# A change to a kernel

A Trainium2 kernel in raw Bass. Each change is traced through the code before it is run; then its result is given, and at the end why.

## The inputs

From the reference program:

~~~python
kernel_name = 'mk_prb_d1_jaxref_r8_c2dca7'
_drawn_inputs = setup_inputs
def setup_inputs(seed: int=0):
    np.random.seed(seed)
    _w = jnp.asarray
    def _L0_attn_setup():
        import math
        import jax, jax.numpy as jnp
        import numpy as np
        B, S, D, H = (1, 256, 256, 16)
        HD = D // H
        SCALE = HD ** (-0.5)
        EPS = 1e-05
        def _layernorm(y, w, b):
            mu = jnp.mean(y, -1, keepdims=True)
            var = jnp.mean((y - mu) ** 2, -1, keepdims=True)
            return (y - mu) * jax.lax.rsqrt(var + EPS) * w + b
        key = jax.random.key(seed)
        ks = jax.random.split(key, 8)
        std = D ** (-0.5)
        return {'x': jax.random.normal(ks[0], (B, S, D), jnp.float32), 'wq': jax.random.normal(ks[1], (D, D), jnp.float32) * std, 'wk': jax.random.normal(ks[2], (D, D), jnp.float32) * std, 'wv': jax.random.normal(ks[3], (D, D), jnp.float32) * std, 'wg': jax.random.normal(ks[4], (D, D), jnp.float32) * std, 'wo': jax.random.normal(ks[5], (D, D), jnp.float32) * std, 'ln_w': jnp.ones((D,), jnp.float32), 'ln_b': jnp.zeros((D,), jnp.float32)}
    _L0_attn_in = _L0_attn_setup()
    def _L0_ffn_setup():
        import jax, jax.numpy as jnp
        import numpy as np
        B, S, H = (1, 64, 256)
        I = 192
        E = 32
        K = 4
        SCALE = 1.8
        key = jax.random.key(seed)
        ks = jax.random.split(key, 9)
        init = lambda k, shape: jax.random.normal(k, shape, jnp.float32) * (1.0 / np.sqrt(shape[-1]))
        return {'x': jax.random.normal(ks[0], (B, S, H), jnp.float32), 'router_w': init(ks[1], (E, H)), 'router_b': jnp.zeros((E,), jnp.float32), 'gate_w': init(ks[2], (E, I, H)), 'up_w': init(ks[3], (E, I, H)), 'down_w': init(ks[4], (E, H, I)), 'shared_gate_w': init(ks[5], (I, H)), 'shared_up_w': init(ks[6], (I, H)), 'shared_down_w': init(ks[7], (H, I))}
    _L0_ffn_in = _L0_ffn_setup()
    _d = {'L0_attn_x': _L0_attn_in['x'], 'L0_attn_wq': _L0_attn_in['wq'], 'L0_attn_wk': _L0_attn_in['wk'], 'L0_attn_wv': _L0_attn_in['wv'], 'L0_attn_wg': _L0_attn_in['wg'], 'L0_attn_wo': _L0_attn_in['wo'], 'L0_attn_ln_w': _L0_attn_in['ln_w'], 'L0_attn_ln_b': _L0_attn_in['ln_b'], 'L0_ffn_router_w': _L0_ffn_in['router_w'], 'L0_ffn_router_b': _L0_ffn_in['router_b'], 'L0_ffn_gate_w': _L0_ffn_in['gate_w'], 'L0_ffn_up_w': _L0_ffn_in['up_w'], 'L0_ffn_down_w': _L0_ffn_in['down_w'], 'L0_ffn_shared_gate_w': _L0_ffn_in['shared_gate_w'], 'L0_ffn_shared_up_w': _L0_ffn_in['shared_up_w'], 'L0_ffn_shared_down_w': _L0_ffn_in['shared_down_w']}
    _x0 = _d['L0_attn_x']
    _d['L0_attn_x'] = jax.random.normal(jax.random.fold_in(jax.random.key(seed), 1), (2, 512, 256), dtype=_x0.dtype)
    del _x0
    return _d
def setup_inputs(seed=0):
    import zlib
    import numpy as np
    out = dict(_drawn_inputs(seed))
    spreads = {'L0_attn_ln_w': (1.0, 0.2), 'L0_attn_ln_b': (0.0, 0.1), 'L0_ffn_router_b': (0.0, 0.1)}
    factors = {}
    for name, (base, spread) in spreads.items():
        noise = np.random.default_rng([zlib.crc32(name.encode()), seed]).standard_normal(out[name].shape)
        drawn = base * np.exp(spread * noise) if base else spread * noise
        out[name] = jnp.asarray(drawn.astype(out[name].dtype))
    for name, factor in factors.items():
        out[name] = (out[name] * factor).astype(out[name].dtype)
    return out
~~~

## The kernel

This version passes the check below. Parts that the changes do not touch are left out, as marked.

~~~python
from contextlib import ExitStack
import numpy as np
import concourse.bass as bass
from concourse import mybir
F32 = mybir.dt.float32
BF16 = mybir.dt.bfloat16
U32 = mybir.dt.uint32
I32 = mybir.dt.int32
ALU = mybir.AluOpType
ACT = mybir.ActivationFunctionType
AX_X = mybir.AxisListType.X
P = 128
BATCH, SEQ, D = 2, 512, 256
TOK = BATCH * SEQ
NT = TOK // P
CPB = SEQ // P
KT = D // P
# ... lines 18 to 21 left out
E, TOPK, I = 32, 4, 192
I2 = I - P
RSCALE = 1.8
ROWS = TOK * TOPK
NA = NT * TOPK
MB = 3 * P
XW = KT * MB + D
EW = XW + P
PAIRS = E // 2
# ... lines 31 to 34 left out
SUB = 32
SUBS = P // SUB
OW = XW + D
SW = XW + D
GROUPS = NT // 2
HEAD = ((0,), (1,), (2, 3), (4, 5), (6, 7))
# ... lines 41 to 49 stand in the diff
HOT_STEPS = {(3, "y"): 5, (4, "z"): 6, (4, "rows"): 2, (5, "tok"): 1, (5, "qk"): 2, (5, "vg"): 11}
HOT_PARTS = 2
DVE_ROWS = {n: (0, 1, 2, 3) for n in range(5)} | {5: (2, 3)}
PE_TILES = (5, 6, 7)
PE_ROWS = tuple((n, k) for n in PE_TILES for k in range(TOPK) if k not in DVE_ROWS.get(n, ()))
WARM_UP = 17
CT = 32
C_ID = 0
C_PM = C_ID + P
C_BM = C_PM + 2
# ... lines 60 to 69 left out
C_END = C_ED + E
# ... lines 71 to 73 left out
def constants():
# ... lines 75 to 97 left out
    decay = np.zeros((P, H, P))
    for s in range(H):
# ... lines 100 to 117 stand in the diff
SEQ_Y = result_order()
Y_AT = {b: k for k, b in enumerate(SEQ_Y)}
SENT = [sum(k % YRING == w for k in range(len(SEQ_Y))) for w in range(YRING)]
X_ORDER = [b for b in SEQ_X if b[0] == "O" or b[1] % 2 == 0]
X_AT = {b: k for k, b in enumerate(X_ORDER)}
def build(nc, x, consts, decay, w_router, w_qkvg, w_out, lnwb, rbias, w_exp, w_late, w_ovf2, w_shared, xn_rows, xnt_rows, y_rows, out):
    with ExitStack() as ctx:
        def sb(name, shape, dt=F32):
            return ctx.enter_context(nc.sbuf_tensor(name, shape, dt))
# ... lines 127 to 146 left out
        x_sb = sb("x_sb", [P, NT, D])
        cst = sb("cst", [P, C_END])
# ... lines 149 to 173 left out
        base = early(E)
# ... lines 175 to 224 left out
        zT = early(KT * P)
        xg_mem = sb("xg_mem", [P, RING * D])
# ... lines 227 to 254 stand in the diff
        back = w_early[:, 0:NA * D].rearrange("p (t k d) -> p t k d", t=NT, k=TOPK)
        bank = [ctx.enter_context(nc.psum_tensor(f"bank{i}", [P, 512], F32)) for i in range(8)]
# ... lines 257 to 264 stand in the diff
        c2_in = sem("c2_in")
        r_in = sem("r_in")
# ... lines 267 to 292 left out
        ytok_sb = sem("ytok_sb")
# ... lines 294 to 304 left out
        sadd_sb = sem("sadd_sb")
        sc_ps = sem("sc_ps")
        sc_sb = sem("sc_sb")
# ... lines 308 to 320 left out
        we_in = [sem(f"we_in{p}") for p in range(PAIRS)]
        wo_in = [sem(f"wo_in{j}") for j in range(STATIC_O)]
# ... lines 323 to 340 left out
        xt_sb = sem("xt_sb")
        gu_ps = sem("gu_ps")
        sil_sb = sem("sil_sb")
        h_sb = sem("h_sb")
        dn_ps = sem("dn_ps")
        ys_sb = sem("ys_sb")
        sent = [sem(f"sent{i}") for i in range(YRING)]
        ow_sb = sem("ow_sb")
        og_ps = sem("og_ps")
        osil_sb = sem("osil_sb")
# ... lines 351 to 359 left out
        l_xb = sem("l_xb")
# ... lines 361 to 366 left out
        l_y = sem("l_y")
# ... lines 368 to 380 left out
        def need(eng, semaphore, value):
            if not isinstance(value, int) or value > 0:
                eng.wait_ge(semaphore, value)
        def landed_with(p):
            return p // BATCH_IN * BATCH_IN + BATCH_IN - 1 if p < EARLY else p
        def later_rounds(eng, body):
            eng.wait_ge(eid_sb, 16)
            rounds = eng.value_load(eid_row[0:1, P:P + 1], min_val=0, max_val=MAX_O - STATIC_O)
            with eng.If(rounds > 0):
                with eng.Fori(0, MAX_O - STATIC_O) as q:
# ... lines 391 to 397 stand in the diff
        @block.sync
        def _(sp):
            def tokens_in(u):
                s = slice(HEAD[u][0], HEAD[u][-1] + 1)
                sp.dma_start(x_sb[:, s, :], x_v[:, s, :]).then_inc(x_in[u], 16)
# ... lines 403 to 409 left out
            sp.dma_start(cst[:, C_BM:C_END], consts[:, C_BM:C_END]).then_inc(c2_in, 16)
# ... lines 411 to 413 left out
            for half in range(2):
                s = slice(half * NT // 2, (half + 1) * NT // 2)
                sp.wait_ge(xn_done, (half + 1) * NT // 2)
# ... lines 417 to 423 left out
            def overflow_in(experts, signal):
                for j, e in enumerate(experts):
                    sp.dma_start(o_mem[I2:P, j * OW + XW:(j + 1) * OW], w_ovf2[bass.ds(e * I2, I2), :]).then_inc(signal, 16)
# ... lines 427 to 447 left out
            for j in range(STATIC_O):
                experts = overflow_experts(SUBS * j)
                if j == 0:
                    sp.wait_ge(we_in[PAIRS - 1], 16)
# ... lines 452 to 455 left out
                if j == 0:
                    sp.dma_start(ws_mem[:, :], w_shared).then_inc(ws_in, 16)
            sp.wait_ge(xt_ps, len(X_ORDER))
            sp.dma_start(xg_mem[:, :], xnt_rows).then_inc(xnt_in, 16)
            def later(q):
# ... lines 461 to 467 left out
            for t in range(NT):
                sp.dma_start(back[:, t], y_v[t]).then_inc(back_in[t], 16)
            for t in range(NT):
                if t in PE_TILES:
                    sp.wait_ge(sadd_sb, t + 1)
                else:
                    sp.wait_ge(tot_sb[t], 1)
                sp.dma_start(out_v[:, t, :], x_sb[:, t, :]).then_inc(out_done, 16)
            sp.wait_ge(out_done, 16 * NT)
        @block.scalar
        def _(act):
            act.dma_start(cst[:, 0:C_BM], consts[:, 0:C_BM]).then_inc(c_in, 16)
# ... lines 480 to 488 left out
            def take_queries_keys(t):
# ... lines 490 to 492 left out
                for par in range(2):
                    nc.scalar.activation(qeo[:, t % 2, par * KT * P:(par + 1) * KT * P], ps_qk[:, 0:KT * P], ACT.Copy,
                                         scale=cst[:, C_PM + par:C_PM + par + 1]).then_inc(q_ready, 1)
                nc.scalar.copy(qk[:, t % 2, :], ps_qk[:, :]).then_inc(qk_sb, 1)
            def take_logits_transposed():
                act.wait_ge(lgT_ps, 1)
                nc.scalar.copy(lgT[:, :], ps_vg[:, 0:2 * P]).then_inc(lgT_sb, 1)
# ... lines 500 to 513 left out
            def take_values_gate(t):
                act.wait_ge(vg_ps, t + 1)
                nc.scalar.copy(v[:, t % 2, :], ps_vg[:, 0:D]).then_inc(vg_sb, 1)
                if t >= 3:
                    act.wait_ge(z_sb, t - 2)
                nc.scalar.activation(gate[:, t % 3, :], ps_vg[:, D:2 * D], ACT.Silu).then_inc(vg_sb, 1)
            def take_transposed(t):
                act.wait_ge(trb_ps, t + 1)
                nc.scalar.copy(zT[:, :], ps_po[:, D:2 * D]).then_inc(trb_sb, 1)
            def take_outputs(t):
                act.wait_ge(y_ps, t + 1)
                nc.scalar.copy(yT[:, :], ps_y[:, 0:D]).then_inc(yt_sb, 1)
            def take_output_tokens(t):
                act.wait_ge(yt_ps, t + 1)
                nc.scalar.copy(ytok[:, t % 2, :], ps_y[:, D:2 * D]).then_inc(ytok_sb, 1)
            def normalise_output(t):
                act.wait_ge(nm_sb, t + 1)
                if t >= 2:
                    act.wait_ge(z_sb, t - 1)
                nc.scalar.activation(yn[:, t % 2, :], ytok[:, t % 2, :], ACT.Identity, scale=yrstd[:, t % 2:t % 2 + 1],
# ... lines 534 to 554 stand in the diff
            def copy_static(b, j):
                need(act, od_ps, b)
# ... lines 557 to 563 stand in the diff
                                act.wait_ge(eid_sb, 16)
                                act.wait_ge(o_ps, NT)
                                for p in range(PAIRS):
# ... lines 567 to 596 stand in the diff
            take_values_gate(0)
            for t in range(NT - 1):
# ... lines 599 to 626 left out
            take_pair_tokens(0)
            take_output_tokens(NT - 2)
            gate_unit(0)
            normalise_output(NT - 3)
# ... lines 631 to 652 stand in the diff
            def diagonals(n):
                for i, (m, k) in enumerate(PE_ROWS):
# ... lines 655 to 663 stand in the diff
        def _(pool):
            steps = [0]
# ... lines 666 to 681 left out
            def gate_output(t):
# ... lines 683 to 690 left out
                nc.gpsimd.tensor_tensor(z[:, t % 2, :], z1[:, :], gate[:, t % 3, :], ALU.mult).then_inc(z_sb, 1)
# ... lines 692 to 710 left out
            def scatter(k):
                pool.wait_ge(ys_sb, k + 1)
# ... lines 713 to 739 left out
            nc.gpsimd.tensor_copy(lt_bf[:, :], cst[:, C_LT:C_LT + P]).then_inc(pool_cst, 1)
# ... lines 741 to 769 left out
            def later(q):
# ... lines 771 to 775 left out
                pool.wait_ge(l_y, q + 1)
# ... lines 777 to 785 left out
        def _(dve):
# ... lines 787 to 852 left out
            def mark_choices():
                by_k = chosen[:, :, :].rearrange("p (t k) e -> p t k e", k=TOPK)
                step(nc.vector.tensor_tensor(mask_half[:, :, :, :], by_k[:, :, 0:2], by_k[:, :, 2:4], ALU.add))
                nc.vector.tensor_tensor(mask[:, :, :], mask_half[:, :, 0], mask_half[:, :, 1], ALU.add).then_inc(mask_sb, 1)
# ... lines 857 to 905 left out
            def code_blocks(half):
                a = slice(half * NA // 2, (half + 1) * NA // 2)
                dve.wait_ge(blk_sb, 1)
                nc.vector.tensor_tensor(blk_code[:, a, 0:NB], blk_hot[:, a, :],
                                        cst[:, C_TK + a.start:C_TK + a.stop].unsqueeze(2).broadcast_to([P, NA // 2, NB]),
                                        ALU.mult).then_inc(hot_sb, 1)
            def take_inverse():
                dve.wait_ge(inv_ps, 1)
                nc.vector.tensor_copy(inv[:, :], ps_qk[:, 0:2 * NB]).then_inc(inv_sb, 1)
# ... lines 915 to 931 left out
            def decay_scores(t, r):
# ... lines 933 to 935 left out
                nc.vector.tensor_tensor(st[:, 4 * r * P:4 * (r + 1) * P], ps_s[r][:, :],
                                        dec[:, 4 * r * P:4 * (r + 1) * P], ALU.mult).then_inc(sc_sb, 1)
            def decay_keys(t):
# ... lines 939 to 941 left out
                nc.vector.tensor_tensor(ktok[:, :].rearrange("p (h d) -> p h d", h=H),
                                        ps_po[:, 0:D].rearrange("p (h d) -> p h d", h=H),
                                        cst[:, C_KD:C_KD + H].unsqueeze(2).broadcast_to([P, H, HD]),
                                        ALU.mult).then_inc(kt_sb, 1)
            def update_state(t):
                dve.wait_ge(pr_ps, states_before(t) + 1)
                first = t % CPB == 0
                to = state if first else pmask
# ... lines 950 to 961 left out
            def add_residual(t):
                dve.wait_ge(o_ps, t + 1)
                nc.vector.tensor_tensor(x_sb[:, t, :], x_sb[:, t, :], ps_po[:, D:2 * D], ALU.add).then_inc(res_sb, 1)
            def gate_output(t):
# ... lines 966 to 971 left out
                nc.vector.tensor_tensor(z[:, t % 2, :], z1[:, :], gate[:, t % 3, :], ALU.mult).then_inc(z_sb, 1)
            def output_moments(t):
                dve.wait_ge(ytok_sb, t + 1)
                step(nc.vector.bn_stats(ystats[:, :], ytok[:, t % 2, :]))
                step(nc.vector.bn_aggr(ymv[:, t % 2, :], ystats[:, :]))
                nc.vector.tensor_scalar(yvar[:, t % 2:t % 2 + 1], ymv[:, t % 2, 1:2], EPS, None, ALU.add)
# ... lines 978 to 1003 stand in the diff
                    gate_output(NT - 3)
                    output_moments(NT - 1)
                    gate_output(NT - 2)
# ... lines 1007 to 1027 stand in the diff
                        update_state(t - 1)
                    if t == T_INVERT and r == 3:
# ... lines 1030 to 1077 left out
                    code_blocks(0)
                if t == T_RANK - 1:
# ... lines 1080 to 1086 stand in the diff
                    dve.wait_ge(sent[w], 16 * SENT[w])
                nc.vector.tensor_copy(gidx[:, 0:1], codes[:, bass.ds(E + STATIC_O + q, 1), 0])
                nc.vector.tensor_copy(sidx[:, 0:1], codes[:, bass.ds(E + STATIC_O + q, 1), 1]).then_inc(l_idx, 1)
# ... lines 1090 to 1096 stand in the diff
            dve.sem_inc(l_end, 1)
            def shared_hidden(i):
                dve.wait_ge(ssil_sb, 2 * (i + 1))
                need(dve, sdn_ps, 2 * (i - 1))
                nc.vector.tensor_tensor(hSA[:, i % 2, :], silSA, ps_sa[i % 2][:, 2 * P:4 * P], ALU.mult).then_inc(sh_sb, 1)
                for j in range(2):
                    half, c = slice(j * I2, (j + 1) * I2), slice(j * P, (j + 1) * P)
                    nc.vector.tensor_tensor(hSC[half, i % 2, :], silSC[0:I2, c], ps_sc[i % 2][0:I2, c], ALU.mult
                                            ).then_inc(sh_sb, 1)
            done = {}
            def add_sums(n):
# ... lines 1108 to 1114 stand in the diff
                    if n not in PE_TILES:
                        dve.wait_ge(sadd_sb, n + 1)
# ... lines 1117 to 1119 left out
                ins = nc.vector.scalar_tensor_tensor(x_sb[:, n, :], back[:, n, k, :], rw[:, a:a + 1], x_sb[:, n, :],
                                                     ALU.mult, ALU.add)
# ... lines 1122 to 1159 left out
        def _(pe):
# ... lines 1161 to 1240 left out
            def scores(t):
                pe.wait_ge(q_ready, 2 * (t + 1))
                pe.wait_ge(qk_sb, t + 1)
                if t >= 1:
                    pe.wait_ge(sc_sb, 4 * t)
                for g in range(KT):
                    for r in range(HG // 2):
                        rows = slice(CT * r, CT * (r + 1))
# ... lines 1249 to 1280 left out
            def weigh_values(t):
                if t == 0:
                    pe.wait_ge(xnT_sb, 3)
                pe.wait_ge(sc_sb, 4 * t + 4)
# ... lines 1285 to 1300 left out
            def transpose_back(t):
                pe.wait_ge(z_sb, t + 1)
                pe.wait_ge(st_sb, states_before(min(t + 2, NT)))
                need(pe, res_sb, t)
                for g in range(KT):
                    last = nc.tensor.transpose(ps_po[:, D + g * P:D + (g + 1) * P], z[:, t % 2, g * P:(g + 1) * P], ident)
                last.then_inc(trb_ps, 1)
            def project_out(t):
                pe.wait_ge(trb_sb, t + 1)
                if t == 0:
                    pe.wait_ge(w_in, 48)
                o = ps_po[:, D:2 * D]
                for g in range(KT):
                    last = nc.tensor.matmul(o, zT[:, g * P:(g + 1) * P], wo[:, g, :], start=(g == 0), stop=(g == KT - 1))
                last.then_inc(o_ps, 1)
            def transpose_pair(p):
                for j in range(2):
                    k = AT["P", 2 * p + j]
                    pe.wait_ge(tok_in[k % RING], 16 * (k // RING + 1))
                if p >= 2:
                    pe.wait_ge(xt_sb, X_AT["P", 2 * (p - 2)] + 1)
                for j in range(2):
                    k = AT["P", 2 * p + j]
                    for g in range(KT):
                        last = nc.tensor.transpose(ps_xt[p % 2][:, (2 * g + j) * P:(2 * g + j + 1) * P],
                                                   xg[:, k % RING, g * P:(g + 1) * P], ident)
                last.then_inc(xt_ps, 1)
            def transpose_overflow(rows):
                for g in range(KT):
                    last = nc.tensor.transpose(ps_ot[:, g * P:(g + 1) * P], rows[:, g * P:(g + 1) * P], ident)
                return last
# ... lines 1332 to 1393 stand in the diff
            def overflow_tokens(j):
# ... lines 1395 to 1451 stand in the diff
            pe.wait_ge(wqk_in, 16)
            project_qk(0)
# ... lines 1454 to 1459 left out
            for t in range(NT):
# ... lines 1461 to 1495 left out
                if t >= 2 and more:
                    project_out(t - 2)
# ... lines 1498 to 1501 left out
                if t == 0:
                    transpose_tokens(4)
# ... lines 1504 to 1511 stand in the diff
                pe.wait_ge(l_xb, q + 1)
                pe.wait_ge(l_w, 16 * SUBS * (q + 1))
                pe.wait_ge(l_wc, SUBS * (q + 1))
# ... lines 1515 to 1519 left out
            def shared_gate_up(i):
                if i == 0:
# ... lines 1522 to 1528 stand in the diff
                    for g in range(KT):
                        o = g * MB + m * P
                        last = nc.tensor.matmul(to, ws_mem[:, o:o + P], xnT_back[:, g, n],
                                                start=(g == 0), stop=(g == KT - 1))
                last.then_inc(sgu_ps, 1)
            def shared_down(i):
                pe.wait_ge(sh_sb, 3 * (i + 1))
                if i == 0:
# ... lines 1537 to 1549 stand in the diff
            def weigh_routed(n):
                rows = [(i, k) for i, (m, k) in enumerate(PE_ROWS) if m == n]
# ... lines 1552 to 1561 stand in the diff
                    later_rounds(pe, later)
                shared_down(i - 1)
# ... lines 1564 to 1566 left out
def expert_weights(a):
    gate, up, down = (a["ffn_" + n + "_w"] for n in ("gate", "up", "down"))
# ... lines 1569 to 1579 left out
    rows = np.concatenate(pairs, axis=1)
# ... lines 1581 to 1585 left out
def shared_weights(a):
    gate, up, down = (a["ffn_shared_" + n + "_w"] for n in ("gate", "up", "down"))
# ... lines 1588 to 1624 left out
~~~

## The check

Each version is built for the chip and then run in the instruction-level simulator with its race detector on. The run must end, and the outputs must be finite and agree with the reference within bounds. A version can fail by a data race, a semaphore race, a deadlock, NaN or inf, wrong values, a read of memory that it has not written, or a refusal by the build. The simulator fills memory that was never written with NaN and refuses most reads of bytes that still belong to an earlier tile.

## Change 1, to the kernel above

~~~diff
--- before.py
+++ after.py
@@ -41,9 +41,11 @@
 STATIC_O = 4
 MAX_O = (TOPK * (TOK - P) // SUB) // SUBS
 NB = E + MAX_O
-O_BASE = (4, 7, 10, 12)
+O_BASE = (3, 6, 9, 12)
+DEPTH = 2
+UNITS = 3
 RING = 8
-AHEAD = 4
+AHEAD = 8
 YRING = 4
 T_RANK, T_INVERT, T_EXPERT = 2, 6, 6
 POOL_HOT = range(5, 10)
@@ -100,18 +102,19 @@
         decay[:, s] = np.where(dist >= 0, SCALE * gammas[head_of_slot(s)] ** np.maximum(dist, 0), 0.0)
     return c.astype(np.float32), decay.reshape(P, H * P).astype(np.float32)
 def token_blocks():
-    seq = [("P", 0), ("P", 1)]
+    seq = [("P", n) for n in range(2 * DEPTH)]
     for p in range(PAIRS):
-        if p + 1 < PAIRS:
-            seq += [("P", 2 * p + 2), ("P", 2 * p + 3)]
+        if p + DEPTH < PAIRS:
+            seq += [("P", 2 * (p + DEPTH)), ("P", 2 * (p + DEPTH) + 1)]
         if p in O_BASE:
             seq.append(("O", O_BASE.index(p)))
     return seq
 def result_order():
     seq = []
-    for s in range(1, PAIRS + 1):
-        pair, o = [("P", 2 * s - 2), ("P", 2 * s - 1)], [("O", O_BASE.index(s - 2))] if s - 2 in O_BASE else []
-        seq += o + pair
+    for s in range(DEPTH, PAIRS + DEPTH):
+        p = s - DEPTH
+        o = [("O", O_BASE.index(s - 3))] if s - 3 in O_BASE else []
+        seq += o + [("P", 2 * p), ("P", 2 * p + 1)]
     return seq
 SEQ_X = token_blocks()
 AT = {b: k for k, b in enumerate(SEQ_X)}
@@ -227,28 +230,28 @@
         xg = xg_mem[:, :].rearrange("p (a b) -> p a b", a=RING)
         pos_hot = xg_mem[:, :].bitcast(BF16).rearrange("p (a b) -> p a b", a=NA)
         xb_mem = sb("xb_mem", [P, 5 * KT * P])
-        xbT = xb_mem[:, 0:4 * KT * P].rearrange("p (a b) -> p a b", a=2)
+        xbT = [xb_mem[:, 0:2 * KT * P], xb_mem[:, 2 * KT * P:4 * KT * P], cst[:, C_BM:C_BM + 2 * KT * P]]
         xbO = xb_mem[:, 4 * KT * P:5 * KT * P]
         y_mem = sb("y_mem", [P, YRING * D])
         ysb = y_mem[:, :].rearrange("p (a b) -> p a b", a=YRING)
         mask_half = y_mem[:, 0:NT * E].bitcast(BF16).rearrange("p (t k e) -> p t k e", t=NT, k=TOPK // 2)
         prod = y_mem[:, 0:NA * E].rearrange("p (a b) -> p a b", a=NA)
-        h_mem = sb("h_mem", [P, 12 * P + 2 * I + 2 * P])
+        h_mem = sb("h_mem", [P, 15 * P + 2 * I])
         blk_hot = xb_mem[:, 0:NA * NB // 2].bitcast(BF16).rearrange("p (a b) -> p a b", a=NA)
         blk_code = h_mem[:, 0:NA * NB].bitcast(BF16).rearrange("p (a b) -> p a b", a=NA)
         silA = h_mem[:, 0:2 * P].rearrange("p (a b) -> p a b", a=2)
         silC = h_mem[:, 2 * P:4 * P].rearrange("p (a b) -> p a b", a=2)
-        hA = h_mem[:, 4 * P:8 * P].rearrange("p (a b) -> p a b", a=4)
-        hC = h_mem[:, 8 * P:10 * P].rearrange("p (a b) -> p a b", a=2)
-        silO = h_mem[:, 12 * P:12 * P + I]
-        hO = h_mem[:, 12 * P + I:12 * P + 2 * I]
-        hTO = h_mem[:, 10 * P:12 * P]
+        hA = h_mem[:, 4 * P:10 * P].rearrange("p (a b) -> p a b", a=2 * UNITS)
+        hC = h_mem[:, 10 * P:13 * P].rearrange("p (a b) -> p a b", a=UNITS)
+        hTO = h_mem[:, 13 * P:15 * P]
+        silO = h_mem[:, 15 * P:15 * P + I]
+        hO = h_mem[:, 15 * P + I:15 * P + 2 * I]
         ws_mem = sb("ws_mem", [P, SW])
         xnT_back = xg_mem[:, :].rearrange("p (g n) -> p g n", g=KT)
         silSA = h_mem[:, 0:2 * P]
         silSC = h_mem[:, 2 * P:4 * P]
-        hSA = h_mem[:, 4 * P:8 * P].rearrange("p (a b) -> p a b", a=2)
-        hSC = h_mem[:, 8 * P:10 * P].rearrange("p (a b) -> p a b", a=2)
+        hSA = h_mem[:, 6 * P:10 * P].rearrange("p (a b) -> p a b", a=2)
+        hSC = h_mem[:, 11 * P:13 * P].rearrange("p (a b) -> p a b", a=2)
         gidx = sb("gidx", [P, 1], U32)
         sidx = sb("sidx", [P, 1], U32)
         diag = w_early[:, NA * D:NA * D + len(PE_ROWS) * P].rearrange("p (a b) -> p a b", b=P)
@@ -257,8 +260,9 @@
         ps_tr, ps_qk, ps_vg, ps_sg, ps_s0, ps_s1, ps_y, ps_po = bank
         ps_s = [ps_s0, ps_s1, ps_sg, ps_tr]
         ps_f = [ps_s0, ps_s1, ps_y, ps_po, ps_qk]
-        ps_xt, ps_gu, ps_dn, ps_og, ps_ot = [ps_qk, ps_vg], [ps_s0, ps_s1], [ps_sg, ps_tr], ps_y, ps_po
-        ps_sa, ps_sc, ps_sd = ps_xt, ps_gu, [ps_dn, [ps_og, ps_ot]]
+        ps_xt, ps_gu, ps_dn, ps_o = [ps_qk, ps_vg], [ps_s0, ps_s1, ps_sg], [ps_tr, ps_y], ps_po
+        ps_ot = ps_o[:, KT * P:2 * KT * P]
+        ps_sa, ps_sc, ps_sd = ps_xt, [ps_sg, ps_s0], [ps_tr, ps_s1, ps_y, ps_po]
         ident = cst[:, C_ID:C_ID + P]
         x_in = [sem(f"x_in{i}") for i in range(len(HEAD))]
         c_in = sem("c_in")
@@ -391,7 +395,13 @@
                     with eng.If(q < rounds):
                         body(q)
         def down_bank(p, j):
-            return ps_dn[j][:, 0:D] if p < PAIRS - 1 else ps_sd[1][j][:, 0:D]
+            if p == PAIRS - 1:
+                return [ps_dn[p % 2], ps_o][j][:, 0:D]
+            return ps_dn[p % 2][:, j * D:(j + 1) * D]
+        def down_count(p, j):
+            return p + 1 + (j if p == PAIRS - 1 else 0)
+        def shared_bank(n):
+            return ps_sd[n % 4][:, 0:D]
         def x_done(k):
             kind, n = SEQ_X[k]
             return X_AT[kind, n - n % 2 if kind == "P" else n] + 1
@@ -534,21 +544,22 @@
                                      bias=shift_y[:, t % 2:t % 2 + 1]).then_inc(yn_sb, 1)
             def take_pair_tokens(p):
                 act.wait_ge(xt_ps, X_AT["P", 2 * p] + 1)
-                need(act, gu_ps, 2 * (p - 1))
-                nc.scalar.copy(xbT[:, p % 2, :], ps_xt[p % 2][:, :]).then_inc(xt_sb, 1)
+                need(act, gu_ps, 2 * (p - 2))
+                nc.scalar.copy(xbT[p % 3], ps_xt[p % 2][:, :]).then_inc(xt_sb, 1)
             def take_overflow_tokens(j):
                 act.wait_ge(xt_ps, X_AT["O", j] + 1)
-                nc.scalar.copy(xbO, ps_ot[:, 0:KT * P]).then_inc(xt_sb, 1)
+                nc.scalar.copy(xbO, ps_ot).then_inc(xt_sb, 1)
             def gate_unit(n):
                 act.wait_ge(gu_ps, n + 1)
-                gu, c = ps_gu[n % 2], slice(2 * P, 3 * P)
+                need(act, h_sb, 2 * (n - 1))
+                gu, c = ps_gu[n % UNITS], slice(2 * P, 3 * P)
                 nc.scalar.activation(silA[:, n % 2, :], gu[:, 0:P], ACT.Silu).then_inc(sil_sb, 1)
                 nc.scalar.activation(silC[0:I2, n % 2, :], gu[I2:P, c], ACT.Silu).then_inc(sil_sb, 1)
             def gate_overflow(signal):
-                nc.scalar.activation(silO[:, 0:P], ps_og[:, 0:P], ACT.Silu).then_inc(signal, 1)
-                nc.scalar.activation(silO[:, P:I], ps_og[:, 2 * P + I2:MB], ACT.Silu).then_inc(signal, 1)
+                nc.scalar.activation(silO[:, 0:P], ps_o[:, 0:P], ACT.Silu).then_inc(signal, 1)
+                nc.scalar.activation(silO[:, P:I], ps_o[:, 2 * P + I2:MB], ACT.Silu).then_inc(signal, 1)
             def take_overflow_hidden():
-                return nc.scalar.copy(hTO, ps_ot[:, KT * P:2 * KT * P])
+                return nc.scalar.copy(hTO, ps_ot)
             def copy_weights(i, j):
                 e = act.value_load(eid_row[0:1, bass.ds(i, 1)], min_val=0, max_val=E - 1)
                 return nc.scalar.copy(o_mem[:, j * OW:j * OW + XW], w_mem[:, bass.ds(e * EW, XW)])
@@ -557,7 +568,7 @@
                 copy_weights(SUBS * b + j, j).then_inc(ow_sb, 1)
             def copies(s, half):
                 for b, base in enumerate(O_BASE):
-                    when = [(base - 1, 1), (base, 0), (base, 0), (base, 1)] if b in (1, 2) else [(base, 0), (base, 0), (base, 1), (base, 1)] if b == 0 else [(base, 1)] * SUBS
+                    when = [(base, 1)] * (SUBS - 1) + [(base + 1, 0)]
                     for j in range(SUBS):
                         if when[j] == (s, half):
                             if b == 0 and j == 0:
@@ -567,30 +578,31 @@
                                     act.wait_ge(we_in[landed_with(p)], 16)
                             copy_static(b, j)
             def expert_step(s):
+                if 2 <= s < PAIRS - DEPTH:
+                    take_pair_tokens(s + DEPTH)
+                if s > 0:
+                    gate_unit(2 * s)
+                copies(s, 0)
                 if s == 1:
+                    take_pair_tokens(3)
+                    take_transposed(NT - 2)
+                    normalise_output(NT - 1)
+                if s == 2:
+                    take_transposed(NT - 1)
+                gate_unit(2 * s + 1)
+                if s == 0:
                     take_transposed(NT - 3)
                     normalise_output(NT - 2)
-                if 0 < s < PAIRS - 1:
-                    take_pair_tokens(s + 1)
-                if 0 < s < PAIRS:
-                    gate_unit(2 * s)
-                if s == 1:
-                    take_transposed(NT - 2)
-                    normalise_output(NT - 1)
+                    take_pair_tokens(2)
+                copies(s, 1)
+                if s in O_BASE:
+                    take_overflow_tokens(O_BASE.index(s))
+                if s - 1 in O_BASE:
+                    act.wait_ge(og_ps, O_BASE.index(s - 1) + 1)
+                    gate_overflow(osil_sb)
                 if s - 2 in O_BASE:
                     act.wait_ge(oht_ps, O_BASE.index(s - 2) + 1)
                     take_overflow_hidden().then_inc(oht_sb, 1)
-                if s in O_BASE and s - 2 not in O_BASE:
-                    take_overflow_tokens(O_BASE.index(s))
-                copies(s, 0)
-                if s < PAIRS:
-                    gate_unit(2 * s + 1)
-                if s in O_BASE and s - 2 in O_BASE:
-                    take_overflow_tokens(O_BASE.index(s))
-                copies(s, 1)
-                if s - 1 in O_BASE:
-                    act.wait_ge(og_ps, O_BASE.index(s - 1) + 1)
-                    gate_overflow(osil_sb)
             take_features(0)
             take_queries_keys(0)
             take_features(1)
@@ -631,22 +643,21 @@
             take_outputs(NT - 1)
             take_pair_tokens(1)
             take_output_tokens(NT - 1)
-            for s in range(PAIRS + 1):
+            for s in range(PAIRS):
                 expert_step(s)
-                if s == 1:
-                    take_transposed(NT - 1)
             def later(q):
                 act.wait_ge(l_xt, q + 1)
-                nc.scalar.copy(xbO, ps_ot[:, 0:KT * P]).then_inc(l_xb, 1)
+                nc.scalar.copy(xbO, ps_ot).then_inc(l_xb, 1)
                 for j in range(SUBS):
                     copy_weights(SUBS * STATIC_O + SUBS * q + j, j).then_inc(l_wc, 1)
                 act.wait_ge(l_og, q + 1)
                 gate_overflow(l_sil)
                 act.wait_ge(l_ht, q + 1)
                 take_overflow_hidden().then_inc(l_hb, 1)
-            later_rounds(act, later)
             def shared_gate(i):
                 act.wait_ge(sgu_ps, i + 1)
+                if i == 0:
+                    act.wait_ge(h_sb, 4 * PAIRS)
                 need(act, sh_sb, 3 * i)
                 nc.scalar.activation(silSA, ps_sa[i % 2][:, 0:2 * P], ACT.Silu).then_inc(ssil_sb, 1)
                 nc.scalar.activation(silSC[0:I2, :], ps_sc[i % 2][I2:P, 0:2 * P], ACT.Silu).then_inc(ssil_sb, 1)
@@ -655,9 +666,10 @@
                     if m == n:
                         a = n * TOPK + k
                         nc.scalar.activation(diag[:, i, :], ident, ACT.Copy, scale=rw[:, a:a + 1]).then_inc(diag_sb, 1)
-            act.wait_ge(dn_ps, 2 * PAIRS)
             for i in range(GROUPS):
                 shared_gate(i)
+                if i == 0:
+                    later_rounds(act, later)
                 if i < len(PE_TILES):
                     diagonals(PE_TILES[i])
         @block.gpsimd
@@ -978,26 +990,28 @@
                 nc.vector.tensor_scalar(yhalf[:, t % 2:t % 2 + 1], ymv[:, t % 2, 1:2], EPS, -0.5, ALU.add, ALU.mult).then_inc(mo_sb, 1)
             def multiply_unit(n):
                 dve.wait_ge(sil_sb, 2 * (n + 1))
-                gu, p, c = ps_gu[n % 2], n // 2, slice(2 * P, 3 * P)
-                need(dve, dn_ps, 2 * (p - 1))
-                nc.vector.tensor_tensor(hA[:, n % 4, :], silA[:, n % 2, :], gu[:, P:2 * P], ALU.mult).then_inc(h_sb, 1)
+                gu, p, c = ps_gu[n % UNITS], n // 2, slice(2 * P, 3 * P)
+                need(dve, dn_ps, p - 2)
+                nc.vector.tensor_tensor(hA[:, n % (2 * UNITS), :], silA[:, n % 2, :], gu[:, P:2 * P], ALU.mult).then_inc(h_sb, 1)
                 half = slice(0, I2) if n % 2 == 0 else slice(I2, P)
-                nc.vector.tensor_tensor(hC[half, p % 2, :], silC[0:I2, n % 2, :], gu[0:I2, c], ALU.mult).then_inc(h_sb, 1)
+                nc.vector.tensor_tensor(hC[half, p % UNITS, :], silC[0:I2, n % 2, :], gu[0:I2, c], ALU.mult).then_inc(h_sb, 1)
             def take_result(k, ps):
                 w = k % YRING
                 need(dve, sent[w], 16 * (k // YRING))
-                nc.vector.tensor_copy(ysb[:, w, :], ps[:, 0:D]).then_inc(ys_sb, 1)
+                nc.vector.tensor_copy(ysb[:, w, :], ps).then_inc(ys_sb, 1)
             def multiply_overflow(signal):
-                nc.vector.tensor_tensor(hO[:, 0:P], silO[:, 0:P], ps_og[:, P:2 * P], ALU.mult).then_inc(signal, 1)
-                nc.vector.tensor_tensor(hO[:, P:I], silO[:, P:I], ps_og[:, 2 * P:2 * P + I2], ALU.mult).then_inc(signal, 1)
-            def results(s):
+                nc.vector.tensor_tensor(hO[:, 0:P], silO[:, 0:P], ps_o[:, P:2 * P], ALU.mult).then_inc(signal, 1)
+                nc.vector.tensor_tensor(hO[:, P:I], silO[:, P:I], ps_o[:, 2 * P:2 * P + I2], ALU.mult).then_inc(signal, 1)
+            def results(p):
                 for j in range(2):
-                    dve.wait_ge(dn_ps, 2 * s + j + 1)
-                    take_result(Y_AT["P", 2 * s + j], down_bank(s, j))
+                    dve.wait_ge(dn_ps, down_count(p, j))
+                    take_result(Y_AT["P", 2 * p + j], down_bank(p, j))
             def overflow_result(j):
                 dve.wait_ge(od_ps, j + 1)
-                take_result(Y_AT["O", j], ps_og)
+                take_result(Y_AT["O", j], ps_o[:, 0:D])
             def expert_step(s):
+                if s - 3 in O_BASE:
+                    overflow_result(O_BASE.index(s - 3))
                 if s < PAIRS:
                     multiply_unit(2 * s)
                 if s == 0:
@@ -1007,21 +1021,17 @@
                     add_residual(NT - 3)
                 if s == 1:
                     gate_output(NT - 1)
-                if s == 2:
-                    add_residual(NT - 1)
-                if s == PAIRS - 1:
-                    results(s - 1)
                 if s < PAIRS:
                     multiply_unit(2 * s + 1)
                 if s == 1:
                     add_residual(NT - 2)
-                if s - 2 in O_BASE:
-                    overflow_result(O_BASE.index(s - 2))
+                if s == 2:
+                    add_residual(NT - 1)
+                if s >= DEPTH:
+                    results(s - DEPTH)
                 if s - 1 in O_BASE:
                     dve.wait_ge(osil_sb, 2 * (O_BASE.index(s - 1) + 1))
                     multiply_overflow(oh_sb)
-                if 1 <= s and s != PAIRS - 1:
-                    results(s - 1)
             for t in range(NT):
                 for r in range(HG // 2):
                     if t == NT - 1 and r == 2:
@@ -1080,7 +1090,7 @@
                     spread_choices()
                 if t == T_RANK + 3:
                     one_hot_positions(1)
-            for s in range(PAIRS + 1):
+            for s in range(PAIRS + DEPTH):
                 expert_step(s)
             def later(q):
                 for w in range(YRING):
@@ -1090,7 +1100,7 @@
                 dve.wait_ge(l_sil, 2 * (q + 1))
                 multiply_overflow(l_h)
                 dve.wait_ge(l_od, q + 1)
-                nc.vector.tensor_copy(ysb[:, 0, :], ps_og[:, 0:D]).then_inc(l_y, 1)
+                nc.vector.tensor_copy(ysb[:, 0, :], ps_o[:, 0:D]).then_inc(l_y, 1)
                 dve.wait_ge(l_sent, 16 * (q + 1))
                 dve.sem_inc(l_turn, 1)
             later_rounds(dve, later)
@@ -1108,7 +1118,7 @@
                 dve.wait_ge(sdn_ps, n + 1)
                 if n in done:
                     dve.wait_ge(dve_step, done[n])
-                nc.vector.tensor_tensor(x_sb[:, n, :], x_sb[:, n, :], ps_sd[n // 2 % 2][n % 2][:, 0:D], ALU.add).then_inc(sadd_sb, 1)
+                nc.vector.tensor_tensor(x_sb[:, n, :], x_sb[:, n, :], shared_bank(n), ALU.add).then_inc(sadd_sb, 1)
             def add_routed(n, k):
                 if k == DVE_ROWS[n][0]:
                     dve.wait_ge(back_in[n], 16)
@@ -1332,62 +1342,67 @@
             def gate_up(n):
                 p, j = n // 2, n % 2
                 pe.wait_ge(xt_sb, X_AT["P", 2 * p] + 1)
-                need(pe, h_sb, 2 * (n - 1))
+                need(pe, h_sb, 2 * (n - UNITS + 1))
                 if j == 0:
                     pe.wait_ge(we_in[landed_with(p)], 16)
-                if n < 2:
+                if n < UNITS:
                     pe.wait_ge(sc_sb, 4 * (NT - 1) + n + 1)
                 w = pair_weights(p)
                 for m in range(3):
                     for g in range(KT):
                         o = j * EW + g * MB + m * P
-                        last = nc.tensor.matmul(ps_gu[j][:, m * P:(m + 1) * P], w[:, o:o + P],
-                                                xbT[:, p % 2, (2 * g + j) * P:(2 * g + j + 1) * P],
+                        last = nc.tensor.matmul(ps_gu[n % UNITS][:, m * P:(m + 1) * P], w[:, o:o + P],
+                                                xbT[p % 3][:, (2 * g + j) * P:(2 * g + j + 1) * P],
                                                 start=(g == 0), stop=(g == KT - 1))
                 last.then_inc(gu_ps, 1)
             def down(p):
                 pe.wait_ge(h_sb, 4 * p + 4)
-                if p >= 1:
-                    pe.wait_ge(ys_sb, Y_AT["P", 2 * p - 1] + 1)
+                if p == 0:
+                    pe.wait_ge(sc_sb, 4 * NT)
+                if p == 1:
+                    pe.wait_ge(ytok_sb, NT)
+                if p >= 2:
+                    pe.wait_ge(ys_sb, Y_AT["P", 2 * p - 3] + 1)
                 w = pair_weights(p)
                 w2 = w.rearrange("p (j c) -> p j c", j=2)[:, :, XW:EW]
                 for j in range(2):
-                    nc.tensor.matmul(ps_dn[j][:, 0:D], hA[:, 2 * (p % 2) + j, :], w[:, j * EW + KT * MB:j * EW + XW],
-                                     start=True, stop=False)
+                    nc.tensor.matmul(down_bank(p, j), hA[:, (2 * p + j) % (2 * UNITS), :],
+                                     w[:, j * EW + KT * MB:j * EW + XW], start=(j == 0), stop=False, skip_group_check=True)
                 for j in range(2):
                     rows = slice(j * I2, (j + 1) * I2)
-                    nc.tensor.matmul(ps_dn[j][:, 0:D], hC[rows, p % 2, :], w2[rows],
-                                     start=False, stop=True).then_inc(dn_ps, 1)
+                    last = nc.tensor.matmul(down_bank(p, j), hC[rows, p % UNITS, :], w2[rows],
+                                            start=False, stop=True, skip_group_check=True)
+                last.then_inc(dn_ps, 1)
             def down_one(p, j):
                 pe.wait_ge(h_sb, 4 * p + 2 * j + 2)
-                pe.wait_ge(ys_sb, Y_AT["O", STATIC_O - 1] + 1)
+                pe.wait_ge(ys_sb, Y_AT["P", 2 * p - 3] + 1 if j == 0 else Y_AT["O", STATIC_O - 1] + 1)
                 w, rows = pair_weights(p), slice(j * I2, (j + 1) * I2)
                 w2 = w.rearrange("p (j c) -> p j c", j=2)[:, :, XW:EW]
-                nc.tensor.matmul(ps_sd[1][j][:, 0:D], hA[:, 2 * (p % 2) + j, :], w[:, j * EW + KT * MB:j * EW + XW],
-                                 start=True, stop=False)
-                nc.tensor.matmul(ps_sd[1][j][:, 0:D], hC[rows, p % 2, :], w2[rows],
+                nc.tensor.matmul(down_bank(p, j), hA[:, (2 * p + j) % (2 * UNITS), :],
+                                 w[:, j * EW + KT * MB:j * EW + XW], start=True, stop=False)
+                nc.tensor.matmul(down_bank(p, j), hC[rows, p % UNITS, :], w2[rows],
                                  start=False, stop=True).then_inc(dn_ps, 1)
             def overflow_gate_up():
                 for g in range(KT):
                     for j in range(SUBS):
                         rows = slice(SUB * j, SUB * (j + 1))
                         o = j * OW + g * MB
-                        last = nc.tensor.matmul(ps_og[rows, 0:MB], xbO[:, g * P + SUB * j:g * P + SUB * (j + 1)],
+                        last = nc.tensor.matmul(ps_o[rows, 0:MB], xbO[:, g * P + SUB * j:g * P + SUB * (j + 1)],
                                                 o_mem[:, o:o + MB], start=(g == 0), stop=(g == KT - 1),
                                                 skip_group_check=True)
                 return last
             def transpose_overflow_hidden():
                 for g, f in enumerate((0, I2)):
-                    last = nc.tensor.transpose(ps_ot[:, (KT + g) * P:(KT + g + 1) * P], hO[:, f:f + P], ident)
+                    last = nc.tensor.transpose(ps_ot[:, g * P:(g + 1) * P], hO[:, f:f + P], ident)
                 return last
             def overflow_down():
                 for j in range(SUBS):
                     rows = slice(SUB * j, SUB * (j + 1))
-                    nc.tensor.matmul(ps_og[rows, 0:D], hTO[:, SUB * j:SUB * (j + 1)],
+                    nc.tensor.matmul(ps_o[rows, 0:D], hTO[:, SUB * j:SUB * (j + 1)],
                                      o_mem[:, j * OW + KT * MB:j * OW + XW], start=True, stop=False, skip_group_check=True)
                 for j in range(SUBS):
                     rows = slice(SUB * j, SUB * (j + 1))
-                    last = nc.tensor.matmul(ps_og[rows, 0:D], hTO[I2:P, P + SUB * j:P + SUB * (j + 1)],
+                    last = nc.tensor.matmul(ps_o[rows, 0:D], hTO[I2:P, P + SUB * j:P + SUB * (j + 1)],
                                             o_mem[I2:P, j * OW + XW:(j + 1) * OW], start=False, stop=True,
                                             skip_group_check=True)
                 return last
@@ -1395,57 +1410,52 @@
                 k = AT["O", j]
                 pe.wait_ge(tok_in[k % RING], 16 * (k // RING + 1))
                 pe.wait_ge(res_sb, NT)
+                if j >= 1:
+                    pe.wait_ge(ys_sb, Y_AT["O", j - 1] + 1)
                 transpose_overflow(xg[:, k % RING, :]).then_inc(xt_ps, 1)
             def gate_up_overflow(j):
                 pe.wait_ge(xt_sb, X_AT["O", j] + 1)
-                pe.wait_ge(ytok_sb, NT)
                 if j >= 1:
                     pe.wait_ge(ys_sb, Y_AT["O", j - 1] + 1)
                 pe.wait_ge(ow_sb, SUBS * (j + 1))
-                pe.wait_ge(wo_in[j], 16 * SUBS)
                 overflow_gate_up().then_inc(og_ps, 1)
             def transpose_hidden(j):
                 pe.wait_ge(oh_sb, 2 * (j + 1))
                 transpose_overflow_hidden().then_inc(oht_ps, 1)
             def down_overflow(j):
                 pe.wait_ge(oht_sb, j + 1)
+                pe.wait_ge(wo_in[j], 16 * SUBS)
                 overflow_down().then_inc(od_ps, 1)
             def expert_step(s):
-                if 0 < s < PAIRS - 1:
-                    transpose_pair(s + 1)
+                if s - 3 in O_BASE:
+                    down_overflow(O_BASE.index(s - 3))
+                if 2 <= s < PAIRS - DEPTH:
+                    transpose_pair(s + DEPTH)
                 if s == 1:
                     project_out(NT - 3)
-                if 0 < s < PAIRS:
+                if s > 0:
                     gate_up(2 * s)
                 if s == 1:
+                    transpose_pair(3)
                     transpose_back(NT - 2)
                 if s == 2:
-                    project_out(NT - 1)
-                if s - 2 in O_BASE:
-                    transpose_hidden(O_BASE.index(s - 2))
-                if s in O_BASE and s - 2 not in O_BASE:
-                    overflow_tokens(O_BASE.index(s))
-                if s == PAIRS - 1:
-                    down(s - 1)
-                if s < PAIRS:
-                    gate_up(2 * s + 1)
+                    transpose_back(NT - 1)
+                gate_up(2 * s + 1)
                 if s == 0:
                     transpose_back(NT - 3)
+                    transpose_pair(2)
                 if s == 1:
                     project_out(NT - 2)
-                if s - 2 in O_BASE:
-                    down_overflow(O_BASE.index(s - 2))
-                if s in O_BASE and s - 2 in O_BASE:
+                if s == 2:
+                    project_out(NT - 1)
+                if s >= DEPTH:
+                    down(s - DEPTH)
+                if s in O_BASE:
                     overflow_tokens(O_BASE.index(s))
                 if s - 1 in O_BASE:
                     gate_up_overflow(O_BASE.index(s - 1))
-                if 1 <= s < PAIRS - 1:
-                    down(s - 1)
-                if s == PAIRS:
-                    down_one(s - 1, 0)
-                    down_one(s - 1, 1)
-                if s == 1:
-                    transpose_back(NT - 1)
+                if s - 2 in O_BASE:
+                    transpose_hidden(O_BASE.index(s - 2))
             transpose_tokens(0)
             warm_up(WARM_UP // 3)
             pe.wait_ge(xnT_sb, 1)
@@ -1504,8 +1514,9 @@
             pe.wait_ge(vg_sb, 2 * NT)
             transpose_pair(1)
             transpose_outputs(NT - 1)
-            for s in range(PAIRS + 1):
+            for s in range(PAIRS):
                 expert_step(s)
+            down(PAIRS - DEPTH)
             def later(q):
                 pe.wait_ge(l_tok, 16 * (q + 1))
                 transpose_overflow(ysb[:, 1, :]).then_inc(l_xt, 1)
@@ -1522,7 +1533,8 @@
                     pe.wait_ge(xnt_in, 16)
                     pe.wait_ge(ws_in, 16)
                     pe.wait_ge(xt_sb, len(X_ORDER))
-                    pe.wait_ge(h_sb, 4 * PAIRS)
+                if i < 2:
+                    pe.wait_ge(h_sb, 4 * PAIRS - 4 + 2 * i)
                 need(pe, sh_sb, 3 * (i - 1))
                 n = slice(i * 2 * P, (i + 1) * 2 * P)
                 for m, to in enumerate((ps_sa[i % 2][:, 0:2 * P], ps_sa[i % 2][:, 2 * P:4 * P], ps_sc[i % 2][:, 0:2 * P])):
@@ -1537,13 +1549,12 @@
                     pe.wait_ge(ys_sb, len(SEQ_Y))
                     pe.wait_ge(l_end, 1)
                 need(pe, sadd_sb, 2 * (i - 1))
-                to = ps_sd[i % 2]
                 for j in range(2):
-                    nc.tensor.matmul(to[j][:, 0:D], hSA[:, i % 2, j * P:(j + 1) * P], ws_mem[:, KT * MB:XW],
+                    nc.tensor.matmul(shared_bank(2 * i + j), hSA[:, i % 2, j * P:(j + 1) * P], ws_mem[:, KT * MB:XW],
                                      start=True, stop=False)
                 for j in range(2):
                     rows, routed = slice(j * I2, (j + 1) * I2), 2 * i + j in PE_TILES
-                    last = nc.tensor.matmul(to[j][:, 0:D], hSC[rows, i % 2, :], ws_mem[rows, XW:SW],
+                    last = nc.tensor.matmul(shared_bank(2 * i + j), hSC[rows, i % 2, :], ws_mem[rows, XW:SW],
                                             start=False, stop=not routed)
                     if not routed:
                         last.then_inc(sdn_ps, 1)
@@ -1552,10 +1563,12 @@
                 pe.wait_ge(back_in[n], 16)
                 pe.wait_ge(diag_sb, rows[-1][0] + 1)
                 for i, k in rows:
-                    last = nc.tensor.matmul(ps_sd[n // 2 % 2][n % 2][:, 0:D], diag[:, i, :], back[:, n, k, :],
+                    last = nc.tensor.matmul(shared_bank(n), diag[:, i, :], back[:, n, k, :],
                                             start=False, stop=(k == TOPK - 1 or (i, k) == rows[-1]))
                 last.then_inc(sdn_ps, 1)
             shared_gate_up(0)
+            down_one(PAIRS - 1, 0)
+            down_one(PAIRS - 1, 1)
             for i in range(1, GROUPS):
                 shared_gate_up(i)
                 if i == 1:
~~~

### Trace

**Step 1. Hunks in order.**
- Constants: `O_BASE = (3, 6, 9, 12)`, `DEPTH = 2`, `UNITS = 3`, `AHEAD` 4 to 8 (`RING` stays 8).
- `token_blocks`, `result_order`: the token and result orders, and so `AT`, `X_AT`, `Y_AT`.
- SBUF: a third `xbT` slot in `cst[:, C_BM:C_BM+512]`; `h_mem` 2176 to 2304 columns; `hA` 6 slots, `hC` 3, `hTO`/`silO`/`hO` moved, `hSA`/`hSC` at 6P and 11P.
- PSUM: `ps_gu` = s0, s1, sg; `ps_dn` = tr, y; `ps_o` = po with `ps_ot` as its upper half; `ps_sc` = sg, s0; `ps_sd` = tr, s1, y, po.
- Helpers `down_bank`, `down_count`, `shared_bank`.
- ACT: slot waits, `copies`, step order, `later_rounds` after `shared_gate(0)`.
- DVE: `multiply_unit`, `results`, overflow result, 18 steps, `shared_bank`.
- PE: `gate_up`, `down` (one `dn_ps` increment per pair), `down_one`, overflow in one bank, step order, shared waits, `down_one` after `shared_gate_up(0)`.

**Step 2. Transpose order.** `SEQ_X` opens P0..P3, then P4,P5 (p=0), P6,P7 (p=1); O0 follows P10,P11 (p=3). `X_ORDER` is pairs 0..5, O0, 6, 7, 8, O1, ..., 14, O3, 15. PE transposes pairs 0 and 1 beforehand, 2 in step 0, 3 in step 1, `s + DEPTH` from step 2, and O at the end of steps 3, 6, 9, 12; step 13 does pair 15. ACT copies in the same order. `X_AT[...] + 1` therefore matches `xt_ps` and `xt_sb`, 20 in all.

**Step 3. Result order.** DVE step s does `overflow_result` for s-3, then `results(s - DEPTH)`. Step 6 gives O0, P8, P9, and `result_order` at s=6 lists the same. Step 15 gives O3 then pair 13; steps 16 and 17 give pairs 14 and 15. All 36 blocks appear.

**Step 4. Slots of `xbT`.** Pair p overwrites pair p-3's slot, whose last reader is unit 2p-5. `need(act, gu_ps, 2 * (p - 2))` counts units 0..2p-5: exact. For p=3 it needs 2, and units 0,1 read slot 0.

**Step 5. Slot 2 over the constants.** Can ACT's `take_pair_tokens(2)` overwrite a constant still in use? It comes after `take_transposed(NT - 3)`, which waits `trb_ps` 6; PE's `transpose_back(5)` waits `z_sb` 6; `gate_output(5)` is in DVE step 0, after the whole attention loop. So `decay_keys`, `code_blocks` and mask reads on DVE are behind it. PE's earlier reads precede its own increment. ACT's `C_PM` and `ident` lie below `C_BM`. GpSimd's reads in left-out lines, and whether `C_END - C_BM` reaches 512, cannot be checked. The printed GpSimd copy of `C_LT` is early.

**Step 6. Gate/up banks.** Unit n reuses unit n-3's bank; `need(pe, h_sb, 2 * (n - 2))` covers units 0..n-3. Unit 3 waits 2, unit 31 waits 58. The DVE multiply follows both ACT reads through `sil_sb`. Units 0,1,2 wait `sc_sb` 29, 30, 31, the score reads of s0, s1, sg. Silu slot n%2 waits `h_sb` 2(n-1), covering unit n-2. The hA and hC slots of pair p-3 are released by `dn_ps` p-2, with one increment per pair: right.

**Step 7. `down` in one bank.** The j=0 big matmul starts and clears the bank's bits, j=1 has `start=False` onto clear bits and overwrites columns 256:512; both tails accumulate. The sums are right in that issue order. The two tails use rows 0:64 and 64:128, two row tiles, and now write one bank, where before they wrote two. The Trainium skill's PSUM page says two TensorE writes from different row tiles into one bank × quadrant can collide. Both are on one engine's queue with matmuls in program order; whether the race detector treats that as a bank conflict is not shown. This stays open as a risk.

**Step 8. Releases of the down banks.** `down(0)` waits `sc_sb` 32, the last read of tr by scores. `down(1)` waits `ytok_sb` 8, the last ACT read of y. `down(p)` waits `Y_AT["P", 2p-3] + 1`, both halves of pair p-2. Pair 15: j=0 in y waits P27 (pair 13), j=1 in po waits O3. `dn_ps` reaches 15 after `down(14)`, then 16 and 17, as `down_count` asks.

**Step 9. Overflow in bank po.** Tokens fill 256:512 after `res_sb` 8 and the previous overflow result. Gate/up writes 0:384 after `xt_sb` counts ACT's copy. Hidden transposes write 256:512 after `oh_sb` 2(j+1), which follows ACT's Silu and both DVE products. Down writes 0:256 after `oht_sb`. The `wo_in` wait moved to `down_overflow`, and only that matmul reads columns XW:OW; `ow_sb` covers the rest. The ACT copies for b wait `od_ps` b, issued at the start of the same PE step.

**Step 10. Cycles at the seam.** PE step 0: `gate_up(1)`, back(5), pair 2. ACT: unit 1, take 5, normalise 6, pair 2. DVE gates 6, then `add_residual(5)` needs `project_out(5)`, first in PE step 1, which needs only ACT's `trb_sb` 6. Step 1: back(6) needs `z_sb` 7 and `res_sb` 6, both from DVE step 0; ACT takes 6 and normalises 7; DVE gates 7. Step 2: back(7) needs `res_sb` 7, set by `add_residual(6)` at the end of DVE step 1. `project_out(7)` precedes `down(0)`, and DVE's `add_residual(7)` precedes `results(0)`. No cycle.

**Step 11. Gathers against scatters.** Result 0 now needs `transpose_pair(4)`, index 9, first; before it needed index 5. Requirement minus `AHEAD` is 1 in both. Beside an O block the gap is 10 against 8, formerly 6 against 4. The GpSimd loop is left out, but the lead grew by exactly 4 with the need. A gather into a reused slot waits for the transpose of the block eight places back (`RING` stays 8).

**Step 12. Tail.** `shared_gate_up(0)` writes sg after `h_sb` 60 (unit 29, the last on sg); group 1 writes s0 after 62 (unit 30). ACT writes `silSA` after `h_sb` 64. Pair 15 uses hA slots 0,1 and hC 0; `hSA` lies on slots 2..5 and `hSC` on hC 1,2, written by DVE after `dn_ps` 17. `shared_bank(n)` repeats every 4, and `sadd_sb` 2(i-1) covers group i-2. The later rounds use po, silO, `hO` and `hTO`, the last three disjoint from the shared buffers; po serves `shared_down` only after them, behind the wait on `l_end`; their tokens follow DVE's last results. ACT passes `shared_gate(0)` on waits that PE and DVE meet before their later rounds.

**Step 13. Space.** `h_mem` grows 512 B per partition; the total cannot be formed.

**Step 14. Weighing.** Every printed count closes. The riskiest new access is ACT's write of `xbT[2]` over `cst`, closed by `pe.wait_ge(z_sb, t + 1)` in `transpose_back(5)`. What remains is the two row tiles in one bank (B), and unseen GpSimd reads or space. The forecast is a pass.

Verdict before the run: it passes the check (chance of passing: 75 in 100).

### Result

The version failed with a data race.

~~~text
PsumBankConflict: PSUM bank conflict (core 0): PE WRITE(bank0) and the earlier PE WRITE(bank0) both use PSUM bank 0, partitions 0-31, and nothing orders them: the earlier instruction is PE instruction #511 and engine PE is only synchronized with PE instructions through #500. PSUM collision: two Tensor Engine matmuls from different row tiles (stationary operands at SBUF partitions 0 and 64, tiling mode 64x128) write the same PSUM bank quadrant (partitions 0-127 and 0-127) without ordering. The PE array runs different row tiles of one tiling mode concurrently; on trn2 this is NRT error 1004 (PSUM_COLLISION) at 4 or more fp32 columns per matmul and silently wrong sums at 1-2 columns.
Prior Instruction I-3334 :  PE Matmult out=[dt.float32@bank0_set:[[512, 128], [1, 256]]] in=[dt.float32@w_mem_set+1024:[[41984, 64], [1152, 2], [1, 128]], dt.float32@h_mem_set+1280:[[2304, 64], [1, 128]]] start_tensor_calc=False stop_tensor_calc=True tile_size=(64, 128) tile_position=(0, 0) 
Current Instruction I-3335 :  PE Matmult out=[dt.float32@bank0_set+256:[[512, 128], [1, 256]]] in=[dt.float32@w_mem_set+2688000:[[41984, 64], [1152, 2], [1, 128]], dt.float32@h_mem_set+148736:[[2304, 64], [1, 128]]] start_tensor_calc=False stop_tensor_calc=True tile_size=(64, 128) tile_position=(64, 0)  update:S[dn_ps]++1
~~~

## Trying a fix

Step 7 left this risk open: in `down`, I-3334 at `tile_position=(0, 0)` and I-3335 at (64, 0) write bank0 (`ps_tr`), with PE synchronized only through #500, before #511. The second tail must wait for the first's completion, so `dn_ps` must again count each tail.

~~~diff
--- before.py
+++ after.py
@@ -400,5 +400,5 @@
             return ps_dn[p % 2][:, j * D:(j + 1) * D]
         def down_count(p, j):
-            return p + 1 + (j if p == PAIRS - 1 else 0)
+            return 2 * p + (j + 1 if p == PAIRS - 1 else 2)
         def shared_bank(n):
             return ps_sd[n % 4][:, 0:D]
@@ -992,5 +992,5 @@
                 dve.wait_ge(sil_sb, 2 * (n + 1))
                 gu, p, c = ps_gu[n % UNITS], n // 2, slice(2 * P, 3 * P)
-                need(dve, dn_ps, p - 2)
+                need(dve, dn_ps, 2 * (p - 2))
                 nc.vector.tensor_tensor(hA[:, n % (2 * UNITS), :], silA[:, n % 2, :], gu[:, P:2 * P], ALU.mult).then_inc(h_sb, 1)
                 half = slice(0, I2) if n % 2 == 0 else slice(I2, P)
@@ -1371,7 +1371,8 @@
                 for j in range(2):
                     rows = slice(j * I2, (j + 1) * I2)
-                    last = nc.tensor.matmul(down_bank(p, j), hC[rows, p % UNITS, :], w2[rows],
-                                            start=False, stop=True, skip_group_check=True)
-                last.then_inc(dn_ps, 1)
+                    if j == 1:
+                        pe.wait_ge(dn_ps, 2 * p + 1)
+                    nc.tensor.matmul(down_bank(p, j), hC[rows, p % UNITS, :], w2[rows],
+                                     start=False, stop=True, skip_group_check=True).then_inc(dn_ps, 1)
             def down_one(p, j):
                 pe.wait_ge(h_sb, 4 * p + 2 * j + 2)
~~~

The wait for `2 * p + 1` orders the first tail before the second. DVE reads either half only at `2 * p + 2`, after both writes; pair 15 keeps separate banks and counts 31 and 32. Slot reuse waits for `2 * (p - 2)`. The PE waits only on its own earlier increment, so no cycle arises. Left-out waits, GpSimd reads of `cst` and a second hidden fault remain the risk, but a pass is likely. Chance of passing: 77 in 100.

The patched version passed the check.

The pass bears out the collision and shows that waiting for the first tail ends it. The patch cures the fault: only the second tail gets a new wait. It gives up the overlap of the two tails and the single `dn_ps` increment per pair, but keeps the shared bank. "`dn_ps` must again count each tail" is too strong: another semaphore could carry the wait. The patched version was not run on a chip.

## Why change 1 failed

The rule that decides the case is in the message and in the Trainium skill's page on PSUM: different row tiles may not write one bank × quadrant at the same time, and software must order them. Disjoint columns do not help. Before the change, `down` wrote `ps_dn[j][:, 0:D]`, one bank per expert. A chip is harmed too: the page measured the collision error for this form at 4 or more columns, and each tail here writes 256.

The trace in hindsight. Step 7 found the exact pair and stopped: "Both are on one engine's queue with matmuls in program order; whether the race detector treats that as a bank conflict is not shown." The rule that it had just quoted speaks of two TensorE writes, so queue order cannot be the exemption. The Trainium skill's page on the tensor engine also says that matmuls of different row groups start about 4 ns apart and overlap.

The printed code closed the question: `rows` gives starts 0 and 64, `down_bank` gives one bank for both j, and no `pe.wait_ge` stood in the tail loop. Every pair from 0 to 14 had this form.

Step 14 then named the write of `xbT[2]` as the riskiest new access and forecast a pass, although the two row tiles stood open as an item of their own. Step 7's result that the sums are right holds only if the tails are ordered, which nothing ensured until the patched version put `pe.wait_ge(dn_ps, 2 * p + 1)` between them.

To carry over. When a change packs outputs from two PSUM banks into one, list the start partitions of each matmul's stationary operand: two different row tiles of one tiling mode writing one bank quadrant with nothing ordering them can collide, even from one PE queue and into disjoint columns.
